# A change to a kernel

A Trainium2 kernel in raw Bass. Each change is traced through the code before it is run; then its result is given, and at the end why.

## The inputs

From the reference program:

~~~python
kernel_name = 'mk_gnn_ffn_d2_gnn_r8_2711c7'
~~~

The reference program's inputs, by name, type and shape:

~~~text
x: float32 [12500, 256]
src: int32 [212500]
dst: int32 [212500]
L0_gnn_W: float32 [256, 256]
L0_gnn_att_src: float32 [4, 64]
L0_gnn_att_dst: float32 [4, 64]
L0_gnn_bias: float32 [256]
L0_ffn_Wr: float32 [256, 8]
L0_ffn_br: float32 [8]
L0_ffn_W1: float32 [8, 256, 256]
L0_ffn_b1: float32 [8, 256]
L0_ffn_g1: float32 [8, 256]
L0_ffn_be1: float32 [8, 256]
L0_ffn_m1: float32 [8, 256]
L0_ffn_v1: float32 [8, 256]
L0_ffn_W2: float32 [8, 256, 256]
L0_ffn_b2: float32 [8, 256]
L0_ffn_g2: float32 [8, 256]
L0_ffn_be2: float32 [8, 256]
L0_ffn_m2: float32 [8, 256]
L0_ffn_v2: float32 [8, 256]
L0_ffn_Wo: float32 [8, 256, 256]
L0_ffn_bo: float32 [8, 256]
L1_gnn_W: float32 [256, 256]
L1_gnn_att_src: float32 [8, 32]
L1_gnn_att_dst: float32 [8, 32]
L1_gnn_bias: float32 [256]
L1_gnn_gamma: float32 [256]
L1_gnn_beta: float32 [256]
L1_ffn_W_gat: float32 [256, 16]
L1_ffn_att_src: float32 [4, 4]
L1_ffn_att_dst: float32 [4, 4]
L1_ffn_b_gat: float32 [16]
L1_ffn_ln_gamma: float32 [16]
L1_ffn_ln_beta: float32 [16]
L1_ffn_W1: float32 [4, 256, 512]
L1_ffn_b1: float32 [4, 512]
L1_ffn_W2: float32 [4, 512, 256]
L1_ffn_b2: float32 [4, 256]
L1_ffn_edge_index: int32 [2, 131072]
~~~

## The kernel

This version passes the check below. Parts that the changes do not touch are left out, as marked.

~~~python
from contextlib import ExitStack
import concourse.bass as bass
from concourse import mybir
ALU = mybir.AluOpType
ACT = mybir.ActivationFunctionType
AX = mybir.AxisListType
F32 = mybir.dt.float32
I32 = mybir.dt.int32
P = 128
NODES, DIM = 12500, 256
NB = -(-NODES // P)
CHUNK = 4
# ... lines 13 to 28 left out
LOT = 4
HELD = 21
SPAN = 32
class Ctx:
# ... lines 33 to 47 left out
    def sem(self, name):
        self.sems.append(self.nc.alloc_semaphore(f"{self.stage}_{name}"))
        return self.sems[-1]
class Link:
    def __init__(self, eng, sem, base=0):
        self.eng, self.sem, self.base, self.n = eng, sem, base, 0
    def on(self, eng):
        self.eng = eng
        return self
    def __call__(self, ins):
        self.n += 1
        ins.then_inc(self.sem, 1)
        self.eng.wait_ge(self.sem, self.base + self.n)
def make_constants(nc, c):
# ... lines 62 to 66 left out
    filled, shaped = c.sem("filled"), c.sem("shaped")
# ... lines 68 to 84 left out
def sort_keys(nc, K, name, src, dst, keys, tag, own, tables):
    M = keys[0].shape[1]
    LB, PB = M.bit_length() - 1, P.bit_length() - 1
    E = src.shape[0]
# ... lines 89 to 98 left out
    with Ctx(nc, name) as c:
# ... lines 100 to 104 left out
        assert tables.SLOTS == PB and tables.LOT == 8
        loaded, numbered, made, stepped, turned, moved = (
            c.sem(n) for n in ("loaded", "numbered", "made", "stepped", "turned", "moved"))
# ... lines 108 to 115 left out
        with nc.Block() as block:
            @block.sync
            def _(sp):
                for ap, t in ((src, srci), (dst, dsti)):
# ... lines 120 to 130 left out
            def _(dve):
# ... lines 132 to 179 left out
                for j in range(1, PB + 1):
                    if j < PB:
                        tables.count(dve, j, 0)
                    for q in range(Q):
                        dve.wait_ge(turned, (j - 1) * 2 * Q + q + 1)
                        (keep, turn), (o_keep, o_turn) = flips(j, across[q][:, :, :]), flips(
                            j, columns(keys[1 - now], q))
                        nc.vector.tensor_copy(o_keep, keep).then_inc(moved, 1)
                        ts(o_turn, turn, -1.0, None, ALU.mult).then_inc(moved, 1)
# ... lines 189 to 226 left out
class FirstTables:
    SLOTS, LOT, STORES = 7, 8, 4
    def __init__(self, nc, K, name, xin, ws, table, ready):
# ... lines 230 to 232 left out
        self.pairs = [range(s * self.LOT, min(s * self.LOT + self.LOT, self.N)) for s in range(self.SLOTS)]
        assert self.pairs[-1].stop == self.N and len(self.pairs[-1]) > 0
        self.done = [p.stop for p in self.pairs]
    def place(self, c):
        L, C = self.LOT, self.ws.shape[2]
# ... lines 238 to 246 left out
        self.x_in = [c.sem(f"x_in{s}") for s in range(2 * L)]
        self.stored = [c.sem(f"stored{s}") for s in range(self.STORES)]
        (self.counted, self.var_ready, self.sd_ready, self.inverted, self.scaled, self.xn_ready, self.xT_ready,
         self.xT_copied, self.h_ready, self.h_copied) = (c.sem(n) for n in (
# ... lines 251 to 266 left out
    def count(self, dve, slot, half):
        nc, mv = self.nc, self.mv[slot % 2]
        pairs = self.pairs[slot][half * self.LOT // 2:(half + 1) * self.LOT // 2]
        for n in pairs:
            dve.wait_ge(self.x_in[n % len(self.x)], 16 * (n // len(self.x) + 1))
            for j in range(2):
                m = nc.vector.bn_stats(self.stats[:, (n % self.LOT) * 2 + j, :], self.x[n % len(self.x)][:, j, :])
        if pairs:
            m.then_inc(self.counted, 1)
            dve.wait_ge(self.counted, sum(len(self.pairs[s]) > h * self.LOT // 2
                                          for s in range(slot + 1) for h in range(2) if (s, h) <= (slot, half)))
            for n in pairs:
                for j in range(2):
                    m = nc.vector.bn_aggr(mv[:, (n % self.LOT) * 2 + j, :], self.stats[:, (n % self.LOT) * 2 + j, :])
# ... lines 281 to 291 left out
    def even(self, act):
# ... lines 293 to 298 left out
        def norm(slot):
# ... lines 300 to 303 left out
            for n in self.pairs[slot]:
                for j in range(2):
                    q = (n % self.LOT) * 2 + j
                    m = nc.scalar.activation(self.xn[n % self.LOT][:, j, :], self.x[n % len(self.x)][:, j, :],
# ... lines 308 to 334 left out
    def multiply(self, pe, slot):
        nc, pairs = self.nc, self.pairs[slot]
        def turn(n):
# ... lines 338 to 340 left out
            for k in range(KC):
                for j in range(2):
                    mm = nc.tensor.transpose(self.xTp[n % 2][:, k, j, :], self.xn[n % self.LOT][:, j, k * P:(k + 1) * P],
# ... lines 344 to 354 left out
        for n in pairs[0:2]:
            turn(n)
        for n in pairs:
            rows(n)
            if n + 2 in pairs:
                turn(n + 2)
class RouterOrder:
    SLOTS, LOCAL, SEP, PIECES = 6, 4, 32, 7
    def __init__(self, nc, K, c, name, src, dst, sorted_keys, seps, firsts, start, count):
        self.nc, self.K, self.src, self.dst, self.start, self.count = nc, K, src, dst, start, count
        self.sorted_keys, self.seps, self.firsts = sorted_keys, seps, firsts
        self.words = sorted_keys.rearrange("(w o) -> w o", o=1)
        E = src.shape[0]
# ... lines 368 to 385 left out
        (self.loaded, self.numbered, self.made, self.stepped, self.turn_ready, self.turned, self.moved, self.emptied,
         self.settled, self.kept, self.firsts_in, self.row_ready, self.seps_in, self.word_ready, self.words_in,
         self.ended, self.start_in) = (c.sem(name + n) for n in (
             "loaded", "numbered", "made", "stepped", "turn_ready", "turned", "moved", "emptied", "settled", "kept",
             "firsts_in", "row_ready", "seps_in", "word_ready", "words_in", "ended", "start_in"))
    def load(self, sp):
        for ap, t in ((self.src, self.srci), (self.dst, self.dsti)):
# ... lines 393 to 411 left out
    def fetch_seps(self, pool, half):
# ... lines 413 to 415 left out
        for b in range(half * NB // 2, (half + 1) * NB // 2):
            self.nc.gpsimd.indirect_dma_start(self.near[:, b, :], None, self.seps,
                                              bass.IndirectOffsetOnAxis(ap=self.rowi[:, b:b + 1], axis=0))\
                .then_inc(self.seps_in, 16)
    def fetch_words(self, pool, half):
        if half == 0:
            pool.wait_ge(self.word_ready, 1)
        for b in range(half * NB // 2, (half + 1) * NB // 2):
            self.nc.gpsimd.indirect_dma_start(self.near[:, b, :].bitcast(I32), None, self.words,
                                              bass.IndirectOffsetOnAxis(ap=self.wordi[:, b:b + 1], axis=0))\
                .then_inc(self.words_in, 16)
    def turn(self, pe, banks, count):
# ... lines 428 to 433 left out
    def vector(self, dve, banks):
# ... lines 435 to 491 left out
        for j in range(1, self.PB + 1):
            now = j % 2
            for q, bank in enumerate(banks):
                dve.wait_ge(turned, turns + q + 1)
                (keep, turn), (o_keep, o_turn) = flips(j, bank[:, :, :]), flips(j, columns(keys[now], q))
                nc.vector.tensor_copy(o_keep, keep).then_inc(moved, 1)
                ts(o_turn, turn, -1.0, None, ALU.mult).then_inc(moved, 1)
# ... lines 499 to 562 left out
        for _ in range(self.SLOTS - 2):
# ... lines 564 to 576 left out
class EdgeSums:
    G, LAG = 42, 1
    def __init__(self, nc, K, c, cols, H, F, table, sorted_keys, start, count, nodes, made, fill, rsum, endi, has):
# ... lines 580 to 588 left out
        self.src = c.sb("resrc", [P, cols], I32)
# ... lines 590 to 599 left out
        self.rows_in = [c.sem(f"rerows_in{j}") for j in range(2)]
        (self.loaded, self.numbered, self.moved, self.ready, self.began_in, self.ad_in, self.piece, self.diff_ready,
         self.exp_ready, self.piece_done, self.kept) = (c.sem("re" + n) for n in (
# ... lines 603 to 618 left out
    def split_keys(self, dve):
        nc, cols, has, first, tmpn = self.nc, self.cols, self.has, self.first, self.tmpn
        dst, dstf, inner, before = self.dst, self.dstf, self.lone, self.run
# ... lines 622 to 626 left out
        link(ts(self.src[:, :], dst[:, 1:cols + 1], NODE_MASK, None, ALU.bitwise_and))
# ... lines 628 to 651 left out
    LOTS, AHEAD = 8, 4
    def fetch(self, pool, outputs):
# ... lines 654 to 656 left out
        nc.gpsimd.indirect_dma_start(self.began[:, :], None, self.table,
                                     bass.IndirectOffsetOnAxis(ap=self.head0[:, 0:1], axis=0)).then_inc(self.began_in, 16)
        for g in range(self.NG + 1):
# ... lines 660 to 662 left out
            lots = [col + n * j // self.LOTS for j in range(self.LOTS)]
            for u in range(col, col + n):
                if u in lots:
                    now = g * self.LOTS + lots.index(u) - self.AHEAD
                    if now > 0:
                        pool.wait_ge(outputs, now)
                nc.gpsimd.indirect_dma_start(self.rows[:, u, :], None, self.table,
                                             bass.IndirectOffsetOnAxis(ap=self.src[:, u:u + 1], axis=0))\
                    .then_inc(self.rows_in[g % 2], 16)
    def load(self, sp, g, col, n):
        if g > 0:
            sp.wait_ge(self.diff_ready, g)
        sp.dma_start(self.ad[:, 0:n, :], self.fill.rearrange("(p c) w -> p c w", p=P)[:, bass.ds(col, n), :])\
          .then_inc(self.ad_in, 16)
    def store(self, sp, g, col, n):
        sp.wait_ge(self.piece_done, g + 1)
        sp.dma_start(self.rsum.rearrange("(p c) w -> p c w", p=P)[:, bass.ds(col, n), :],
                     self.rows[:, bass.ds(col, n), :]).then_inc(self.kept, 16)
# ... lines 681 to 684 left out
    def highs(self, dve, g, col, n, landed):
# ... lines 686 to 689 left out
        first, inner, low = self.first[:, bass.ds(col, n)], self.inner[:, 0:n], self.low[:, 0:n]
        high = lambda a, b: self.rows[:, bass.ds(col + a, b - a), W:X]
# ... lines 692 to 699 left out
        dve.wait_ge(*landed)
        link(tt(score, self.rows[:, bass.ds(col, n), 0:H], ad, ALU.add))
# ... lines 702 to 713 left out
    def sums(self, dve, g, col, n):
# ... lines 715 to 717 left out
        rows = lambda a, b, c, d: self.rows[:, bass.ds(col + a, b - a), c:d]
# ... lines 719 to 730 left out
    def finish(self):
        nc, K, H, W, D, X, NG = self.nc, self.K, self.H, self.W, self.D, self.X, self.NG
        col, n = self.span(NG)
        with Ctx(nc, "rf") as c:
# ... lines 735 to 740 left out
            met, join = c.sb("met", [P, X]), c.sb("join", [P, 3, W])
            merged = c.sb("merged", [P, X])
            (ch, spread, rows_turned, step_ready, step_exp, state_ready, back, met_in, join_ready, join_exp, merge_ready,
             merge_out) = (c.sem(q) for q in (
                 "ch", "spread", "rows_turned", "step_ready", "step_exp", "state_ready", "back", "met_in", "join_ready",
                 "join_exp", "merge_ready", "merge_out"))
            with nc.Block() as block:
# ... lines 748 to 768 left out
                def _(pool):
                    pool.wait_ge(self.kept, 16 * (NG + 1))
                    nc.gpsimd.indirect_dma_start(met[:, :], None, self.rsum,
                                                 bass.IndirectOffsetOnAxis(ap=self.meeti[:, 0:1], axis=0))\
                        .then_inc(met_in, 16)
                    pool.wait_ge(merge_ready, 1)
                    nc.gpsimd.indirect_dma_start(self.rsum, bass.IndirectOffsetOnAxis(ap=self.goali[:, 0:1], axis=0),
# ... lines 776 to 819 left out
def edge_layout(nc, K, name, keys, cols, lay, lasts, arena):
    KB = cols // P
    assert keys.shape[1] == cols and KB % 4 == 0
    with Ctx(nc, name) as c:
# ... lines 824 to 832 left out
        before = c.sb("before", [P, 1])
# ... lines 834 to 839 left out
        (numbered, shifted, beside_in, src_ready, src_done, low_ready, low_done, mark_ready, reach_ready, kept, reach_in,
         head_ready, tallied, tally_ready, counted, cont_ready, scaled, turned, taken, stored, ch) = (c.sem(n) for n in (
# ... lines 842 to 848 left out
        here, there, after = nodef[:, 1:cols + 1], nodef[:, 0:cols], nodef[:, 2:cols + 2]
        with nc.Block() as block:
# ... lines 851 to 871 left out
            def _(pool):
                nc.gpsimd.iota(minus[:, :], [[0, 1]], base=-1, channel_multiplier=1).then_inc(numbered, 1)
                nc.gpsimd.iota(quadi[:, :], [[0, 1]], base=0, channel_multiplier=LOT).then_inc(numbered, 1)
# ... lines 875 to 883 left out
            def _(pe):
                def turn(g):
# ... lines 886 to 896 left out
                for g in range(len(groups) // 2):
                    turn(g)
                pe.wait_ge(mark_ready, 1)
                for g in range(len(groups) // 2, len(groups)):
                    turn(g)
# ... lines 902 to 911 left out
            def _(dve):
# ... lines 913 to 931 left out
                link(ts(work, node[:, :], P - 1, None, ALU.bitwise_and))
                dve.sem_inc(low_ready, 1)
                link(ts(pads, here, float(NB * P), -4.0 * P, ALU.is_ge, ALU.mult))
                dve.wait_ge(low_done, 1)
                link(stt(out=low, in0=low, scalar=-1.0, in1=pads, op0=ALU.mult, op1=ALU.add))
                dve.sem_inc(mark_ready, 1)
                dve.wait_ge(beside_in, 1)
                link(copy(nodef[:, 0:1], besidep[:, 0, 0:1]))
                link(copy(nodef[:, cols + 1:cols + 2], besidep[:, 0, 1:2]))
                link(nc.vector.memset(nodef[0:1, 0:1], -1.0))
                link(tt(ends[:, :, 0, :], tiled(here), tiled(there), ALU.not_equal))
                link(tt(ends[:, :, 1, :], tiled(here), tiled(after), ALU.not_equal))
                link(nc.vector.tensor_reduce(cont[:, :, :], ends[:, :, :, :], AX.X, ALU.max))
                link(ts(cont[:, :, :], cont[:, :, :], LOW, None, ALU.mult))
                dve.sem_inc(cont_ready, 1)
                for g in range(len(groups) // 2):
                    take(g)
                link(ts(headi[:, 0, :], tiled(node[:, :])[:, :, 0], P - 1, None, ALU.bitwise_and))
                link(ts(headi[:, 1, :], tiled(node[:, :])[:, :, 0], 7, None, ALU.arith_shift_right))
                link(copy(headf[:, :, :], headi[:, :, :]))
                dve.wait_ge(turned, len(groups) // 2)
                for q, t in enumerate((srcf, pads)):
                    link(tt(tiled(t), K["iota"][:, :].unsqueeze(1).to_broadcast([P, KB, P]),
                            headf[:, q, :].unsqueeze(2).to_broadcast([P, KB, P]), ALU.is_equal))
                dve.sem_inc(head_ready, 1)
                dve.wait_ge(numbered, 2)
                link(copy(before[:, :], minus[:, :]))
                link(ts(upto[:, :], K["iota"][:, :], before[:, 0:1], None, ALU.is_gt))
                for g in range(len(groups) // 2, len(groups)):
                    take(g)
                dve.wait_ge(tallied, 1)
                link(copy(tally[:, :], tallyp[:, 0, 0:NB]))
                dve.sem_inc(tally_ready, 1)
                dve.wait_ge(reach_in, 16)
                link(ts(away, reach[:, 0:cols], -1.0, before[:, 0:1], ALU.mult, ALU.add))
                link(ts(away, away, P - 1, None, ALU.bitwise_and))
                link(tt(step, reach[:, 1:cols + 1], reach[:, 0:cols], ALU.subtract))
                link(tt(side[:, :, 1], away, step, ALU.is_ge))
                dve.sem_inc(mark_ready, 1)
                dve.wait_ge(counted, 1)
                link(nc.vector.tensor_tensor_scan(tile[:, :], K["ones"][:, 0:NB], countp[:, 1, 0:NB], -1.0, ALU.mult,
                                                  ALU.add))
                link(tt(tile[:, :], tile[:, :], countp[:, 1, 0:NB], ALU.subtract))
                link(tt(tile[:, :], tile[:, :], countp[:, 0, 0:NB], ALU.add))
                link(copy(tilei[:, :], tile[:, :]))
                link(ts(rank[:, :], tilei[:, :], LOT - 1, None, ALU.bitwise_and))
                link(ts(tilei[:, :], tilei[:, :], 2, 9, ALU.arith_shift_right, ALU.logical_shift_left))
                link(tt(rank[:, :], rank[:, :], tilei[:, :], ALU.bitwise_or))
                assert LOT == 4 and P == 128
                link(tt(lasts, rank[:, :], quadi[:, 0:1].to_broadcast([P, NB]), ALU.bitwise_or))
def sum_messages(nc, K, name, tiles, H, table, lay, sums, room, beside):
    W, R, D, G, T = DIM + H, DIM + 2 * H, DIM // H, H // 4, SPAN
    N = tiles // T
    LOTS, LEAD, BANKS, RING = T // LOT, 3, 4, 4
    HEAD = T // 2
    STEPS = 19
    WC, AC = slice(DIM, DIM + H), slice(DIM, DIM + 2 * H)
    HELD = 4
    assert tiles % T == 0 and N % 2 == 1 and H % 4 == 0 and T % BANKS == 0 and LOTS % RING == 0 and LOTS % HELD == 0
    with Ctx(nc, name) as c:
        slot = [room[:, a * T * R:(a + 1) * T * R].rearrange("p (t r) -> p t r", r=R) for a in range(2)]
        now = room[:, 2 * T * R:2 * T * R + HELD * LOT * W].rearrange("p (s w) -> p s w", w=W)
        carried = c.sb("carried", [P, W])
        src = [c.sb(f"src{a}", [P, T], I32) for a in range(2)]
        side = [c.sb(f"side{a}", [P, T, 2]) for a in range(2)]
        mark, keep = ([side[a][:, :, q] for a in range(2)] for q in range(2))
        ends = [c.sb(f"ends{a}", [P, 2, P]) for a in range(2)]
        fm, lm = ([ends[a][:, q, :] for a in range(2)] for q in range(2))
        both_cont = [c.sb(f"cont{a}", [P, T, 2]) for a in range(2)]
        cont = [both_cont[a][:, :, :].rearrange("p t q -> p q t") for a in range(2)]
        to = [c.sb(f"to{q}", [P, LOT, P]) for q in range(RING)]
        inn, innt = c.sb("inn", [P, P]), c.sb("innt", [P, T])
        fill, fwd, ad, bwd = (c.sb(n, [P, G, P]) for n in ("fill", "fwd", "ad", "bwd"))
        score, low = c.sb("score", [P, 2, G, P]), c.sb("low", [P, G, P])
        tails, cin = c.sb("tails", [P, 2, G, T]), c.sb("cin", [P, 2, G, T])
        over = c.sb("over", [P, 2, G, T + 1])
        heads, cinb = c.sb("heads", [P, G, T]), c.sb("cinb", [P, G, T])
        passb = c.sb("passb", [P, G, T + 1])
        fixc = c.sb("fixc", [P, G])
        asrc = c.sb("asrc", [P, 2 * H, T])
# ... lines 1012 to 1018 stand in the diff
             "msg_ready", "cleared", "scanned", "picked", "absolute", "to_ready", "summed", "added", "passed"))
        held = [c.sem(f"held{s}") for s in range(HELD)]
        METAS = 1 + P // T + 1
        with nc.Block() as block:
            @block.sync
            def _(sp):
                def load_src(a, k):
                    sp.dma_start(src[a][:, :], lay["srcs"][:, bass.ds(k * T, T)]).then_inc(src_in[a], 16)
                def load_meta(a, k):
                    sp.dma_start(side[a][:, :, :], lay["side"][:, bass.ds(k * T, T), :]).then_inc(meta_in[a], 16)
                    for q in range(P // T):
                        sp.dma_start(ends[a][q * T:(q + 1) * T, :, :].rearrange("t q e -> t (q e)"),
                                     lay["ends"][bass.ds(k * (2 * T * P), 2 * T * P)].rearrange("(t e) -> t e", e=2 * P))\
                          .then_inc(meta_in[a], 16)
                    sp.dma_start(both_cont[a][:, :, :].rearrange("p t q -> p (t q)"),
# ... lines 1034 to 1040 stand in the diff
                        load_meta(1 - a, k - 1)
                    keep_lots(k - 2, range(LOTS // 2))
                def keep_lots(k, lots):
                    for q in lots:
                        sp.wait_ge(added, k * T + (q + 1) * LOT + BANKS)
                        s = q % HELD
                        sp.dma_start(sums[bass.ds((k * LOTS + q) * P, P), :],
                                     now[:, s * LOT:(s + 1) * LOT, :].rearrange("p u w -> p (u w)"))\
                          .then_inc(held[s], 16)
                for a in range(2):
                    load_src(a, a)
                    load_meta(a, a)
                if beside is not None:
                    beside(sp)
                again(0, 2, 0)
                for i in range(N // 2 - 1):
                    again(1, i * 2 + 3, i)
                    again(0, i * 2 + 4, i + 1)
                keep_lots(N - 3, range(LOTS // 2, LOTS))
                load_meta(0, N - 1)
                for k in (N - 2, N - 1):
                    keep_lots(k, range(LOTS))
                for s in range(HELD):
                    sp.wait_ge(held[s], N * LOTS // HELD * 16)
            @block.gpsimd
            def _(pool):
# ... lines 1067 to 1077 stand in the diff
                for a in range(2):
                    pool.wait_ge(src_in[a], 16)
                    pool.sem_inc(passed, 1)
                    for u in range(T):
                        gather(a, u)
                for i in range(N // 2 - 1):
                    for r in range(2):
                        again(i, r)
                again(N // 2 - 1, 0)
            @block.scalar
            def _(act):
                def rows_to(a, k, q, turn):
                    act.wait_ge(meta_in[a], turn * (16 * METAS) + 16 * METAS)
                    act.wait_ge(summed, k * T + (q + 1) * LOT)
                    s = q % RING
                    for u in range(LOT):
                        ab = nc.scalar.activation(to[s][:, u, :], K["iota"][:, :], ACT.Abs,
                                                  bias=mark[a][:, q * LOT + u:q * LOT + u + 1])
                    ab.then_inc(absolute, 1)
                    act.wait_ge(absolute, k * LOTS + q + 1)
                    nc.scalar.activation(to[s][:, :, :], to[s][:, :, :], ACT.Relu, bias=K["ones"][:, 0:1], scale=-1.0)\
                      .then_inc(to_ready, 1)
                def weights(a, k):
                    act.wait_ge(d_turned, k + 1)
                    nc.scalar.activation(slot[a][:, :, WC], backp[:, 0:G * P].rearrange("p (h t) -> p t h", t=T),
                                         ACT.Exp).then_inc(exp_ready, 1)
                    act.wait_ge(f_turned, k + 1)
# ... lines 1105 to 1111 stand in the diff
                    rows_to(a, k, 0, turn)
                    weights(a, k)
                    for q in range(1, LOTS // 2 + 1):
                        rows_to(a, k, q, turn)
                def late(a, k, turn):
                    for q in range(LOTS // 2 + 1, LOTS):
                        rows_to(a, k, q, turn)
                act.sem_inc(summed, RING * LOT)
                pick(0, 0, 0)
                early(0, 0, 0)
                for i in range(N // 2 - 1):
                    pick(1, i * 2 + 1, i)
                    late(0, i * 2, i)
                    early(1, i * 2 + 1, i)
                    pick(0, i * 2 + 2, i + 1)
                    late(1, i * 2 + 1, i)
                    early(0, i * 2 + 2, i + 1)
                pick(1, N - 2, N // 2 - 1)
                late(0, N - 3, N // 2 - 1)
                early(1, N - 2, N // 2 - 1)
                late(1, N - 2, N // 2 - 1)
                pick(0, N - 1, N // 2)
                early(0, N - 1, N // 2)
                late(0, N - 1, N // 2)
            @block.tensor
            def _(pe):
                def turn_in(k):
                    pe.wait_ge(picked, k + 1)
                    for g in range(2 * G):
                        mm = nc.tensor.transpose(inp[:, g * P:(g + 1) * P],
                                                 asrc[:, 4 * g:4 * g + 4, :].rearrange("p h t -> p (h t)"),
                                                 K["ident"][:, :])
                    mm.then_inc(a_turned, 1)
                def turn_back(k):
                    pe.wait_ge(weighed, k * STEPS + 17)
                    for g in range(G):
                        mm = nc.tensor.transpose(backp[:, g * P:(g + 1) * P], low[:, g, :], K["ident"][:, :])
                    mm.then_inc(d_turned, 1)
                    pe.wait_ge(weighed, k * STEPS + 19)
                    for g in range(G):
                        mm = nc.tensor.transpose(firstp[0:1, g * P:(g + 1) * P], fixc[:, g:g + 1], K["ident"][:, :])
                    mm.then_inc(f_turned, 1)
                def correct(k):
                    pe.wait_ge(to_ready, k * LOTS + 1)
                    pe.wait_ge(fix_ready, k + 1)
                    nc.tensor.matmul(fixp[:, 0:H], to[0][0:1, 0, :], fix[0:1, :], start=True, stop=True)\
                      .then_inc(fixed, 1)
                def add_up(a, k, u):
                    if u % LOT == 0:
                        pe.wait_ge(to_ready, k * LOTS + u // LOT + 1)
                    pe.wait_ge(msg_ready, k * T + u + 1)
                    nc.tensor.matmul(sump[u % BANKS][:, 0:W], to[u // LOT % RING][:, u % LOT, :], slot[a][:, u, 0:W],
                                     start=True, stop=True).then_inc(summed, 1)
                def early(a, k):
                    for u in range(HEAD):
                        add_up(a, k, u)
                        if u == 1:
                            correct(k)
                def both(b, a, k):
                    turn_in(k)
                    for u in range(HEAD, T):
                        if u == HEAD + 15:
                            turn_back(k)
                        add_up(b, k - 1, u)
                    early(a, k)
                turn_in(0)
                turn_back(0)
                early(0, 0)
                for i in range(N // 2 - 1):
                    both(0, 1, i * 2 + 1)
                    both(1, 0, i * 2 + 2)
                both(0, 1, N - 2)
                for u in range(HEAD, T):
                    add_up(1, N - 2, u)
                turn_in(N - 1)
                turn_back(N - 1)
                early(0, N - 1)
                for u in range(HEAD, T):
                    add_up(0, N - 1, u)
            @block.vector
            def _(dve):
# ... lines 1193 to 1196 left out
                def weigh(s, a, k, turn):
                    done = lambda n: dve.wait_ge(weighed, k * STEPS + n)
                    halved = lambda n: dve.wait_ge(scanned, k * 5 + n)
                    if s == 0:
                        dve.wait_ge(meta_in[a], turn * (16 * METAS) + 16 * METAS)
# ... lines 1202 to 1303 left out
                def add(a, k, u, alone=False):
                    before = now[:, (u - 1) % (HELD * LOT), :]
# ... lines 1306 to 1316 left out
                    if u % LOT == 0:
                        s = u // LOT % HELD
                        if u // LOT < HELD:
                            if k > 0:
                                dve.wait_ge(held[s], k * (LOTS // HELD * 16))
                        else:
                            dve.wait_ge(held[s], k * (LOTS // HELD * 16) + 16 * (u // LOT // HELD))
                    dve.wait_ge(summed, k * T + u + 1 + RING * LOT)
                    stt(out=now[:, u % (HELD * LOT), :], in0=before, scalar=keep[a][:, u:u + 1],
# ... lines 1326 to 1333 left out
                def both(o, a, k, turn):
                    for s in range(HEAD):
                        weigh(s, a, k, turn)
# ... lines 1337 to 1346 left out
                nc.vector.memset(now[:, HELD * LOT - 1, :], 0.0).then_inc(added, BANKS)
# ... lines 1348 to 1371 left out
class Sums:
    def __init__(self, nc, c, sums, lasts, acc):
        self.nc, self.rows, self.lasts, self.acc = nc, sums.rearrange("r (u w) -> (r u) w", u=LOT), lasts, acc
        self.arrived = [c.sem(f"sums_arrived{s}") for s in range(2)]
        self.ready = c.sem("sums_ready")
        self.b, self.n, self.due = 0, 0, [0, 0]
    def fetch(self, pool, blocks):
# ... lines 1379 to 1381 left out
        for b in range(self.b, self.b + blocks):
            self.nc.gpsimd.indirect_dma_start(self.acc[:, b % self.acc.shape[1], :], None, self.rows,
                                              bass.IndirectOffsetOnAxis(ap=self.lasts[:, b:b + 1], axis=0))\
# ... lines 1385 to 1391 left out
    def landed(self, eng, n, blocks):
        eng.wait_ge(self.arrived[n % 2], 16 * blocks * (n // 2 + 1))
def begin(nc, c, x, xp, arena, fill, layers):
    extra = ROWS - NODES
    copied = c.sem("x_copied")
# ... lines 1397 to 1401 left out
    with Ctx(nc, "begin") as s:
        loaded, cleared, ch = s.sem("loaded"), s.sem("cleared"), s.sem("ch")
# ... lines 1404 to 1438 left out
def node_tables(nc, K, name, xin, ws, table, bias):
# ... lines 1440 to 1442 left out
    with Ctx(nc, name) as c:
# ... lines 1444 to 1455 left out
        (var_ready, sd_ready, scaled, off_ready, xn_ready, xT_ready, xT_copied, h_ready, h_copied, counted, more_in,
         blank) = (
            c.sem(n) for n in ("var_ready", "sd_ready", "scaled", "off_ready", "xn_ready", "xT_ready", "xT_copied",
                               "h_ready", "h_copied", "counted", "more_in", "blank"))
        x_in = [c.sem(f"x_in{s}") for s in range(XS)]
        stored = [c.sem(f"stored{s}") for s in range(HS)]
        xv = xin.rearrange("(b p) d -> p b d", p=P)
        tv = table.rearrange("(b p) d -> p b d", p=P)
        with nc.Block() as block:
# ... lines 1465 to 1547 left out
            def _(pe):
                def turn(n):
# ... lines 1550 to 1564 left out
                turn(0)
                for n in range(N):
                    if n + 1 < N:
                        turn(n + 1)
# ... lines 1569 to 1576 left out
def finish_and_route(nc, K, name, acc, H, xin, xout, gamma, ws, table, keep, arena, sums, start, count, fill):
    D = DIM // H
    N, R, AHEAD, LATE = NB // 2, 4, 10, 8
# ... lines 1580 to 1583 left out
    with Ctx(nc, name) as c:
        rden = c.sb("rden", [P, NB, H])
        begins, starti = c.sb("begins", [P, NB]), c.sb("starti", [P, NB], I32)
        dest = c.sem("dest")
# ... lines 1588 to 1602 left out
        (par_in, inverted, divided, counted, var_ready, sd_ready, scaled, off_ready, normed, gained, done,
         counted2, var2_ready, sd2_ready, scaled2, off2_ready, xn_ready, xT_ready, xT_copied, h_ready, h_copied,
         kept, placed) = (c.sem(n) for n in (
# ... lines 1606 to 1608 left out
        x_in = [c.sem(f"x_in{s}") for s in range(R)]
        stored = [c.sem(f"stored{s}") for s in range(R)]
# ... lines 1611 to 1614 left out
        with nc.Block() as block:
# ... lines 1616 to 1631 left out
            def _(pool):
                for n in range(AHEAD):
                    sums.fetch(pool, 2)
                for n in range(N):
# ... lines 1636 to 1642 left out
                    for b in range(2 * n, 2 * n + 2):
                        nc.gpsimd.indirect_dma_start(fill, bass.IndirectOffsetOnAxis(ap=starti[:, b:b + 1], axis=0),
# ... lines 1645 to 1692 left out
            def _(pe):
                def turn(n):
# ... lines 1695 to 1711 left out
                turn(0)
                for n in range(N):
                    if n + 1 < N:
                        turn(n + 1)
                    multiply(n)
            @block.vector
            def _(dve):
                tt, stt = nc.vector.tensor_tensor, nc.vector.scalar_tensor_tensor
                def invert(n):
                    sums.landed(dve, n, 2)
# ... lines 1722 to 1799 left out
def mixing_weights(nc, c, name, arena, wr, br, w1, b1, bn1, w2, b2, bn2, wo, bo):
# ... lines 1801 to 1803 left out
    w = {"wrs": c.sb(f"{name}wrs", [P, KC, NE]), "brs": c.sb(f"{name}brs", [P, NE]), "bos": c.sb(f"{name}bos", [P, NE, DIM]),
         "par": c.sb(f"{name}par", [P, 2, 5, NE * KC]), "w_in": c.sem(f"{name}w_in"), "big_in": [c.sem(f"{name}big_in{q}") for q in range(3)],
# ... lines 1806 to 1821 left out
def mix_experts(nc, K, name, acc, H, bias, xin, xout, beta, lifted, w, order, sums):
# ... lines 1823 to 1828 left out
    LINKS, XLINKS, AHEAD = 6, 6, 2
    at = lambda i, J: slice(i % HELD * CHUNK, i % HELD * CHUNK + J)
    with Ctx(nc, name) as c:
# ... lines 1832 to 1845 left out
        (par_ready, root_ready, x_in, var_ready, sd_ready, xn_ready, xT_ready, xT_copied, logits_ready,
         scores_ready, exp_ready, biased, h1_ready, h1_done, h2_ready, h2_done, y_ready,
         y_used, x_used, ysum_ready, stored, passed, ch, normalised, bias_in, raised,
         lifted_out) = (c.sem(n) for n in (
# ... lines 1850 to 1855 left out
        with nc.Block() as block:
            @block.sync
            def _(sp):
# ... lines 1859 to 1862 left out
                def load(i, J=CHUNK):
                    sp.wait_ge(x_used, i + 1)
                    sp.dma_start(x[:, 0:J, :], xv[:, bass.ds(i * CHUNK + CHUNK, J), :]).then_inc(x_in, 16)
# ... lines 1866 to 1873 left out
            def _(pool):
                def store(i, J=CHUNK):
                    pool.wait_ge(ysum_ready, i + 1)
                    rows = acc[:, at(i, J), 0:DIM]
                    pool.dma_start(ov[:, bass.ds(i * CHUNK, J), :], rows).then_inc(stored, 16)
# ... lines 1879 to 1882 left out
                    pool.dma_start(lv[:, bass.ds(i * CHUNK, J), :], rows).then_inc(lifted_out, 16)
# ... lines 1884 to 1945 left out
            def _(pe):
                pe.wait_ge(w_in, 16 * w["loads"])
                def turn(i, J=CHUNK):
# ... lines 1949 to 1962 left out
                def step(i, J, later, level=None):
# ... lines 1964 to 1975 left out
                    for e in range(NE):
# ... lines 1977 to 1982 left out
                        elif later:
                            if level is not None:
                                pe.wait_ge(order.emptied, level + 1)
                            turn(i + 1, later)
# ... lines 1987 to 1997 left out
                        if level is not None and e in (0, 5):
                            order.turn(pe, tp, level * 2 + (1 if e == 0 else 2))
                turn(0)
# ... lines 2001 to 2091 left out
def expert_weights(nc, c, name, arena, w1, b1, w2, b2):
    NE, _, HID = w1.shape
# ... lines 2094 to 2098 left out
    w = {"w1s": parts[0].rearrange("p (e k h) -> p e k h", e=NE, k=KC),
         "w2s": parts[1].rearrange("p (e k h) -> p e k h", e=NE, k=HC),
         "b2s": parts[2].rearrange("p (e d) -> p e d", e=NE), "b1s": c.sb(f"{name}b1s", [P, NE * HC]),
         "w_in": c.sem(f"{name}w_in"), "rest": arena[:, at:]}
# ... lines 2103 to 2112 left out
def expert_outputs(nc, K, name, xin, z, w, edges, room):
# ... lines 2114 to 2122 left out
    with Ctx(nc, name) as c:
# ... lines 2124 to 2133 left out
        (x_in, var_ready, sd_ready, xn_ready, xT_ready, xT_copied, h_ready, h_done, y_ready, y_used, z_ready,
         z_free, stored, passed, ch) = (c.sem(n) for n in names)
        xv = xin.rearrange("(b p) d -> p b d", p=P)
        zv = z.rearrange("(b p) f -> p b f", p=P)
        with nc.Block() as block:
            @block.sync
            def _(sp):
                sp.dma_start(x[:, :, :], xv[:, 0:CHUNK, :]).then_inc(x_in, 16)
                edges.load_keys(sp)
                def step(i, J, later, g=None):
                    if later:
                        sp.wait_ge(xn_ready, i + 1)
                        sp.dma_start(x[:, 0:later, :], xv[:, bass.ds(i * CHUNK + CHUNK, later), :]).then_inc(x_in, 16)
                    for e in range(NE):
                        sp.wait_ge(z_ready, i * NE + e + 1)
                        sp.dma_start(zv[:, bass.ds(i * CHUNK, J), e * DIM:(e + 1) * DIM], zs[e % 2][:, 0:J, :])\
# ... lines 2150 to 2166 left out
            def _(pool):
                assert edges.LOTS == 2 * NE and (edges.NG + 1) * edges.LOTS - 1 - edges.AHEAD <= (NCH - 1) * 2 * NE + LAST // 2 * NE
# ... lines 2169 to 2204 left out
            def _(pe):
                def turn(i, J=CHUNK):
# ... lines 2207 to 2218 left out
                def step(i, J, later):
                    Q = J // 2
                    for e in range(NE):
# ... lines 2222 to 2226 left out
                        if e == NE - 2 and later:
                            turn(i + 1, later)
# ... lines 2229 to 2238 left out
                turn(0)
# ... lines 2240 to 2286 left out
def choose_and_sum(nc, K, name, rsum, endi, has, H, NE, asn, adn, hn, bias, gamma, beta, xin, z, out, arena):
# ... lines 2288 to 2292 left out
    with Ctx(nc, name) as c:
# ... lines 2294 to 2311 left out
        (par_in, score_ready, own_ready, var_ready, sd_ready, top_ready, exp_ready, ch, gated, spread_ready, begun, summed,
         done) = (
            c.sem(n) for n in ("par_in", "score_ready", "own_ready", "var_ready", "sd_ready", "top_ready",
                               "exp_ready", "ch", "gated", "spread_ready", "begun", "summed", "done"))
        sums_in = [c.sem(f"sums_in{q}") for q in range(len(PARTS))]
        x_in = [c.sem(f"x_in{s}") for s in range(XS)]
        stored = [c.sem(f"stored{s}") for s in range(YS)]
        xv, zv = xin.rearrange("(b p) d -> p b d", p=P), z.rearrange("(b p) f -> p b f", p=P)
        ov = out[0:(NB - 2) * P, :].rearrange("(b p) d -> p b d", p=P)
        with nc.Block() as block:
# ... lines 2322 to 2333 left out
            def _(pool):
                for q, (a, b) in enumerate(PARTS):
                    for u in range(a, b):
                        nc.gpsimd.indirect_dma_start(sums[:, u, :], None, rsum,
                                                     bass.IndirectOffsetOnAxis(ap=endi[:, u:u + 1], axis=0))\
# ... lines 2339 to 2484 left out
def gnn_two_layers(nc, a, out):
    def dram(name, shape, dt=F32):
        return nc.dram_tensor(name, shape, dt).ap()
    with Ctx(nc, "k") as c:
# ... lines 2489 to 2516 left out
        E = a["src"].shape[0]
# ... lines 2518 to 2525 left out
        sums = [dram(f"sums{q}", (tiles // LOT * P, LOT * (DIM + heads[q]))) for q in range(2)]
        htab = [dram(f"htab{q}", (NB * P, DIM + 2 * heads[q])) for q in range(2)]
        with Ctx(nc, "so") as s:
            keys = [s.sb(f"keys{j}", [P, slots]) for j in range(2)]
            sort_keys(nc, K, "sk", a["src"], a["dst"], keys, KEY | 1 << NODE_BITS, True,
# ... lines 2531 to 2565 left out
_INS = ['x', 'src', 'dst', 'L0_gnn_W', 'L0_gnn_att_src', 'L0_gnn_att_dst', 'L0_gnn_bias', 'L0_ffn_Wr', 'L0_ffn_br',
# ... lines 2567 to 2587 left out
~~~

## The check

Each version is built for the chip and then run in the instruction-level simulator with its race detector on. The run must end, and the outputs must be finite and agree with the reference within bounds. A version can fail by a data race, a semaphore race, a deadlock, NaN or inf, wrong values, a read of memory that it has not written, or a refusal by the build. The simulator fills memory that was never written with NaN and refuses most reads of bytes that still belong to an earlier tile.

## Change 1, to the kernel above

~~~diff
--- before.py
+++ after.py
@@ -1012,7 +1012,11 @@
         fix = c.sb("fix", [1, H])
         sump = [c.ps(f"sump{j}", [P, 512]) for j in range(BANKS)]
         inp, backp, firstp, fixp = (c.ps(n, [P, 512]) for n in ("inp", "backp", "firstp", "fixp"))
-        src_in, meta_in, landed = ([c.sem(f"{n}{a}") for a in range(2)] for n in ("src_in", "meta_in", "landed"))
+        src_in, meta_in = ([c.sem(f"{n}{a}") for a in range(2)] for n in ("src_in", "meta_in"))
+        landed = [[c.sem(f"landed{a}_{q}") for q in range(LOTS)] for a in range(2)]
+        def all_landed(eng, a, turn):
+            for q in range(LOTS):
+                eng.wait_ge(landed[a][q], (turn + 1) * (16 * LOT))
         (a_turned, d_turned, f_turned, weighed, exp_ready, fix_exp, fix_ready, fixed, corrected, msg_ready, cleared,
          scanned, picked, absolute, to_ready, summed, added, passed) = (c.sem(n) for n in (
              "a_turned", "d_turned", "f_turned", "weighed", "exp_ready", "fix_exp", "fix_ready", "fixed", "corrected",
@@ -1034,7 +1038,7 @@
                                  lay["cont"][bass.ds(k * (2 * T), 2 * T)].partition_broadcast(P))\
                       .then_inc(meta_in[a], 16)
                 def again(a, k, turn):
-                    sp.wait_ge(landed[a], turn * (16 * T) + 16 * T)
+                    all_landed(sp, a, turn)
                     load_src(a, k)
                     if k > 2:
                         keep_lots(k - 3, range(LOTS // 2, LOTS))
@@ -1067,11 +1071,15 @@
                 def gather(a, u):
                     nc.gpsimd.indirect_dma_start(
                         slot[a][:, u, :], None, table,
-                        bass.IndirectOffsetOnAxis(ap=src[a][:, u:u + 1], axis=0)).then_inc(landed[a], 16)
+                        bass.IndirectOffsetOnAxis(ap=src[a][:, u:u + 1], axis=0)).then_inc(landed[a][u // LOT], 16)
                 def again(i, r):
                     pool.wait_ge(src_in[r], i * 16 + 32)
                     for q in range(LOTS):
                         pool.wait_ge(summed, i * (2 * T) + r * T + (q + 1) * LOT + RING * LOT)
+                        if q > 1:
+                            pool.wait_ge(landed[r][q - 2], (i + 2) * (16 * LOT))
+                        else:
+                            pool.wait_ge(landed[1 - r][LOTS + q - 2], (i + r + 1) * (16 * LOT))
                         pool.sem_inc(passed, 1)
                         for u in range(LOT):
                             gather(r, q * LOT + u)
@@ -1105,7 +1113,7 @@
                     nc.scalar.activation(fix[0:1, :], firstp[0:1, 0:G * P].rearrange("p (h t) -> p h t", t=T)[:, :, 0],
                                          ACT.Exp).then_inc(fix_exp, 1)
                 def pick(a, k, turn):
-                    act.wait_ge(landed[a], turn * (16 * T) + 16 * T)
+                    all_landed(act, a, turn)
                     act.wait_ge(weighed, k * STEPS)
                     nc.scalar.copy(asrc[:, :, :], slot[a][:, :, AC].rearrange("p t h -> p h t")).then_inc(picked, 1)
                 def early(a, k, turn):
~~~

### Trace

1. The diff, hunk by hunk.
   - Hunk 1: the two semaphores `landed[a]` become `landed[a][q]`, eight per slot. A helper `all_landed(eng, a, turn)` waits on all eight.
   - Hunk 2: the sync queue's `again` uses the helper before `load_src`.
   - Hunk 3: `gather` increments `landed[a][u // LOT]`. The Pool `again` gains one wait per lot, on the lot issued two lots earlier.
   - Hunk 4: `pick` on ScalarE uses the helper.
   - No buffer, PSUM bank, shape or address changes.

2. Constants and names. `T = SPAN = 32`, `LOT = 4` and `LOTS = T // LOT = 8`. For `u` from 0 to 31, `u // LOT` runs 0 to 7, so each index exists. `HELD` is shadowed locally but not used by the new lines. `LOTS` is assigned at the head of `sum_messages`, before the nested comprehension, and `LOT` is a module constant. The names `landed0_0` to `landed1_7` are distinct under the stage prefix. `all_landed` is defined before the blocks that call it.

3. Semaphore count. Before: 2+2+2, plus 18 named ones, plus 4 `held`, gives 28. After: 2+2+16+18+4 = 42. The Trainium skill gives 256 hardware semaphores per NeuronCore, of which some are reserved. Could the 14 extra ones exhaust them? Semaphores are collected per `Ctx`, whose body is left out, so the live total of the outer contexts cannot be formed. The printed stages hold up to a few dozen each; for example, `FirstTables` allocates 16 `x_in`, 4 `stored` and 10 named ones, beside the sort's own. A stage with 42 is comparable in size.

4. The amount each semaphore receives. A turn of slot `a` issues 32 gathers, four for each `u // LOT`, each adding 16. One turn therefore adds 64 to each `landed[a][q]`. `all_landed` waits for `(turn + 1) * 64`, which is 64 at turn 0 and 128 at turn 1. Across eight semaphores this totals 512 per turn, the old `16 * T`. Requiring all eight is the same condition as the old sum reaching its full amount.

5. Pool, first trips. The opening loop issues 32 gathers into slot 0, then 32 into slot 1.
   - `again(0, 0)`, q = 0: waits `summed >= 4 + 16`, then `landed[1][6] >= (0 + 0 + 1) * 64 = 64`. Lot 6 of slot 1 was issued in the opening loop, so 64 will arrive.
   - q = 1: `landed[1][7] >= 64`, likewise.
   - q = 2: `landed[0][0] >= (0 + 2) * 64 = 128`. The opening turn gave 64, and q = 0 of this call gives the other 64. It was issued two lots earlier on this queue.
   - q = 7: `landed[0][5] >= 128`, issued at q = 5.

6. Pool, second and middle trips.
   - `again(0, 1)`, q = 0: `landed[0][6] >= (0 + 1 + 1) * 64 = 128`. Slot 0 has had its opening turn and `again(0, 0)`, so 128 is exactly the total issued.
   - q = 2: `landed[1][0] >= 128`, the opening turn plus q = 0 of this call.
   - `again(1, 0)`, q = 0: `landed[1][6] >= (1 + 0 + 1) * 64 = 128`. Slot 1 has had two turns, giving 128.
   - General case: for r = 0 the predecessor is slot 1 after i+1 turns, matching `i + 0 + 1`. For r = 1 it is slot 0 after i+2 turns, matching `i + 1 + 1`. No wait asks for more than was already issued.

7. Pool, last trip. `again(N // 2 - 1, 0)` first waits `landed[1][6] >= (N // 2) * 64`. Slot 1 had the opening turn and `N // 2 - 1` calls, which is N // 2 turns, so the value matches. Its q = 2 asks `landed[0][0] >= (N // 2 + 1) * 64`. Slot 0 has had 1 + (N // 2 - 1) turns, plus lot 0 of this call, which matches again.

8. Can the new Pool waits close a cycle? Each waits on a DMA already issued from the same queue. The Trainium skill says the DMA engines do not wait on semaphores; waits happen on the issuer before dispatch. Such a gather therefore completes without help from another engine. The `summed` wait before it is unchanged. `passed` is incremented later than before, but no waiter on it is printed. The increment needs nothing beyond DMA completion, so delay alone closes no loop visible here.

9. Can a wait be met by the wrong increments? The Trainium skill warns that two DMAs in flight on one semaphore can fill an intermediate count.
   - Pool: four gathers share `landed[r][q - 2]`, but the wait asks for their full sum, and the next turn's increments to it are issued later by Pool itself.
   - Sync queue: `all_landed(sp, a, turn)` precedes `load_src(a, k)`. The next turn on slot `a` waits `src_in[r] >= i * 16 + 32`, which only that load supplies. No next-turn increment can precede this wait.
   - ScalarE: `pick` waits before its copy increments `picked`. PE's `turn_in` waits on `picked`, and the products behind `summed` come after the weights derived from that turn. The Pool waits for `summed` on the same lot before refilling it, so the pick wait comes first. The part of this path inside `weigh` is left out, but the change does not touch it.

10. Turns passed to the helper. Sync: `again(0, 2, 0)` needs 64; `again(1, i*2 + 3, i)` needs (i+1)*64; `again(0, i*2 + 4, i + 1)` needs (i+2)*64, after Pool's `again(i, 0)`. ScalarE: `pick(1, N - 2, N // 2 - 1)` needs (N // 2)*64, and `pick(0, N - 1, N // 2)` needs (N // 2 + 1)*64. These equal the final totals of step 7.

11. Does any old use of `landed[a]` as a single semaphore remain? The printed sync, Pool, ScalarE and PE code has none. VectorE lines 1193 to 1196, 1202 to 1303 and several later runs are left out. The printed start of `weigh` waits on `meta_in`, and VectorE can learn of landing through the `picked` and `a_turned` chain. Nothing printed shows a leftover use.

12. Data ordering. Gathers into `slot[a][:, u, :]` keep the `summed` guard against PE's earlier reads. Reads of `src[a]` by the gathers still finish before `load_src` rewrites it, because `all_landed` covers all 32. The added waits only restrict order further. No operand is new, so no engine rule is engaged.

13. Weighing. The riskiest new access is the wait at q = 0 and 1 on the other slot's last two lots. It closes with `(i + r + 1) * (16 * LOT)`, which equals the turns already issued for both r = 0 and r = 1, through the final call. Residual risk is a hidden use of `landed` or the unseen semaphore total. The forecast is that the version should pass.

Verdict before the run: it passes the check (chance of passing: 92 in 100).

### Result

The version passed the check.

## Why change 1 passed

A near version failed with a semaphore race:

~~~text
SemaphoreRace: Pool (I-4464) waits for semaphore $113 g0sm_landed1 >= 448, which can be met by Pool (I-4367) (incremented it to 16), Pool (I-4370) (incremented it to 32), Pool (I-4373) (incremented it to 48), Pool (I-4376) (incremented it to 64), Pool (I-4379) (incremented it to 80), Pool (I-4382) (incremented it to 96), Pool (I-4385) (incremented it to 112), Pool (I-4388) (incremented it to 128), Pool (I-4391) (incremented it to 144), Pool (I-4394) (incremented it to 160), Pool (I-4397) (incremented it to 176), Pool (I-4400) (incremented it to 192), Pool (I-4403) (incremented it to 208), Pool (I-4406) (incremented it to 224), Pool (I-4409) (incremented it to 240), Pool (I-4412) (incremented [cut]
~~~

From that version to this one (the hunks that bear on the fault; 2 others are left out):

~~~diff
--- before.py
+++ after.py
@@ -1013,5 +1013,9 @@
         sump = [c.ps(f"sump{j}", [P, 512]) for j in range(BANKS)]
         inp, backp, firstp, fixp = (c.ps(n, [P, 512]) for n in ("inp", "backp", "firstp", "fixp"))
-        src_in, meta_in, landed = ([c.sem(f"{n}{a}") for a in range(2)] for n in ("src_in", "meta_in", "landed"))
+        src_in, meta_in = ([c.sem(f"{n}{a}") for a in range(2)] for n in ("src_in", "meta_in"))
+        landed = [[c.sem(f"landed{a}_{q}") for q in range(LOTS)] for a in range(2)]
+        def all_landed(eng, a, turn):
+            for q in range(LOTS):
+                eng.wait_ge(landed[a][q], (turn + 1) * (16 * LOT))
         (a_turned, d_turned, f_turned, weighed, exp_ready, fix_exp, fix_ready, fixed, corrected, msg_ready, cleared,
          scanned, picked, absolute, to_ready, summed, added, passed) = (c.sem(n) for n in (
@@ -1068,5 +1072,5 @@
                     nc.gpsimd.indirect_dma_start(
                         slot[a][:, u, :], None, table,
-                        bass.IndirectOffsetOnAxis(ap=src[a][:, u:u + 1], axis=0)).then_inc(landed[a], 16)
+                        bass.IndirectOffsetOnAxis(ap=src[a][:, u:u + 1], axis=0)).then_inc(landed[a][u // LOT], 16)
                 def again(i, r):
                     pool.wait_ge(src_in[r], i * 16 + 32)
@@ -1074,7 +1078,7 @@
                         pool.wait_ge(summed, i * (2 * T) + r * T + (q + 1) * LOT + RING * LOT)
                         if q > 1:
-                            pool.wait_ge(landed[r], (i + 1) * (16 * T) + 16 * LOT * (q - 1))
+                            pool.wait_ge(landed[r][q - 2], (i + 2) * (16 * LOT))
                         else:
-                            pool.wait_ge(landed[1 - r], (i + r) * (16 * T) + 16 * (T + LOT * (q - 1)))
+                            pool.wait_ge(landed[1 - r][LOTS + q - 2], (i + r + 1) * (16 * LOT))
                         pool.sem_inc(passed, 1)
                         for u in range(LOT):
~~~

The place most likely to break is the wait added in the Pool queue's `again`, which must show that one particular lot of four gathers has landed. `landed[1 - r][LOTS + q - 2], (i + r + 1) * (16 * LOT)` asks for every increment issued so far on that lot's own semaphore. `.then_inc(landed[a][u // LOT], 16)` puts only those four gathers per turn on it, so no other lot can supply the count.

The near version kept one `landed[a]` per slot. At `again(0, 0)`, q = 0, it waited for 16 * (32 - 4) = 448 on `landed1`. The opening loop had put 32 gathers there, worth 512, so 448 can be reached by the wrong gathers, including those of lot 7, while lot 6 is still in flight. That is the wait of I-4464; the message names Pool increments counting up from 16 before it is cut.

The rule: a wait short of the full sum of in-flight DMAs on one semaphore does not say which have landed, unless the increments it leaves out are ordered after the wait or after the ones it counts. It comes from the message and the DMA skill page, which says SDMA engines finish independently and asks for one semaphore per in-flight slot. The original kernel's printed waits on `landed[a]` asked for a whole turn, 512 per turn, so they were not partial. The pass shows this under the simulator; a chip run is not run.

The trace in hindsight. Step 9 decided it: four gathers share a semaphore, and the wait asks for their full sum before Pool issues more to it. Steps 5 to 7 supply the counts, which recount correctly: 64 and 128 in the first trips, `(N // 2) * 64` at the last. Step 3 left the live semaphore total open, step 8 whether `passed` has unseen waiters, and steps 9 and 11 the left-out parts of `weigh` and VectorE; the pass settles these for the build and the simulator.

To carry over. When a wait is added to track part of a stream of DMAs on one semaphore, check that it asks for the full sum of everything issued on that semaphore so far. If not, and an increment it leaves out is ordered neither after the wait nor after the increments it counts, wait for the full sum, have the left-out DMAs issued only after the wait, or give each separately awaited group its own semaphore.
